# A change to a kernel

A Trainium2 kernel in Tile for eight cores. Each change is traced through the code before it is run; then its result is given, and at the end why.

## The reference

~~~python
import numpy as np
import jax
import jax.numpy as jnp
def _softmax(x, axis=-1):
    return jax.nn.softmax(x, axis=axis)
def _gelu(x):
    return jax.nn.gelu(x, approximate=True)
def _silu(x):
    return jax.nn.silu(x)
def _sigmoid(x):
    return jax.nn.sigmoid(x)
def _layernorm(x, axis=-1, eps=1e-5):
    m = jnp.mean(x, axis=axis, keepdims=True)
    v = jnp.var(x, axis=axis, keepdims=True)
    return (x - m) / jnp.sqrt(v + eps)
def _scatter_add(tgt, idx, src, axis=0):
    return tgt.at[idx].add(src)
def _segment_sum(src, seg, n):
    return jax.ops.segment_sum(src, seg, n)
kernel_name = 'mk_conv_seq_d1_conv_nchw512_be1c3b'
def setup_float32(seed: int = 0):
    np.random.seed(seed)
    _w = jnp.asarray
    def _rec_inputs():
        import jax
        import jax.numpy as jnp
        _gk = jax.random.key(0)
        x = 7.22e-05 + 1 * jax.random.normal(jax.random.fold_in(_gk, 1), (16, 512, 32, 32), jnp.float32)
        return x
    x = _rec_inputs()
    def _L0_conv_setup():
        import jax, jax.numpy as jnp
        import numpy as np
        EPS_W = 0.0001
        EPS_PIX = 1e-08
        B_CONTRIB = 0.3
        def normalize_weight(w, eps=EPS_W):
            O = w.shape[0]
            fan_in = w.size // O
            wf = w.reshape(O, fan_in)
            n = jnp.linalg.norm(wf, axis=1, keepdims=True)
            alpha = np.float32(np.sqrt(1.0 / fan_in, dtype=np.float32))
            return (wf / (eps + alpha * n)).reshape(w.shape)
        def pixnorm(x, eps=EPS_PIX):
            return x / jnp.sqrt(jnp.mean(x * x, axis=-1, keepdims=True) + eps)
        key = jax.random.key(0)
        k1, k2, k3 = jax.random.split(key, 3)
        B, C, H, W = (16, 512, 32, 32)
        x = jax.random.normal(k1, (B, C, H, W), dtype=jnp.float32)
        w_proj = jax.random.normal(k2, (3 * C, C, 1, 1), dtype=jnp.float32)
        w_out = jax.random.normal(k3, (C, C, 1, 1), dtype=jnp.float32)
        return {'x': x, 'w_proj': w_proj, 'w_out': w_out}
    _L0_conv_all = _L0_conv_setup()
    _L0_conv_in = {k: v for k, v in _L0_conv_all.items() if k in ('w_proj', 'w_out', )}
    del _L0_conv_all
    return {
        "x": x,
        "L0_conv_w_proj": _L0_conv_in["w_proj"],
        "L0_conv_w_out": _L0_conv_in["w_out"],
    }
def reference_float32(x, L0_conv_w_proj, L0_conv_w_out):
    import jax
    import jax.numpy as jnp
    def _L0_conv_ref(x, w_proj, w_out):
        import jax, jax.numpy as jnp
        import numpy as np
        EPS_W = 0.0001
        EPS_PIX = 1e-08
        B_CONTRIB = 0.3
        def normalize_weight(w, eps=EPS_W):
            O = w.shape[0]
            fan_in = w.size // O
            wf = w.reshape(O, fan_in)
            n = jnp.linalg.norm(wf, axis=1, keepdims=True)
            alpha = np.float32(np.sqrt(1.0 / fan_in, dtype=np.float32))
            return (wf / (eps + alpha * n)).reshape(w.shape)
        def pixnorm(x, eps=EPS_PIX):
            return x / jnp.sqrt(jnp.mean(x * x, axis=-1, keepdims=True) + eps)
        B, C, H, W = x.shape
        N = H * W
        d_k = 64
        n_heads = C // d_k
        scale = np.float32(1.0 / np.sqrt(np.sqrt(d_k)))
        fan_in = np.float32(np.sqrt(C, dtype=np.float32))
        wp = normalize_weight(w_proj)[:, :, 0, 0] / fan_in
        wo = normalize_weight(w_out)[:, :, 0, 0] / fan_in
        xf = x.reshape(B, C, N)
        h = jnp.einsum('oc,bcn->bno', wp, xf)
        qkv = h.reshape(B, N, n_heads, 3 * d_k)
        q, k, v = jnp.split(qkv, 3, axis=-1)
        q = pixnorm(q) * scale
        k = pixnorm(k) * scale
        v = pixnorm(v)
        attn = jnp.einsum('bihd,bjhd->bijh', q, k)
        attn = jax.nn.softmax(attn, axis=2)
        res = jnp.einsum('bijh,bjhd->bihd', attn, v)
        res = res.reshape(B, N, C)
        res = jnp.einsum('oc,bnc->bon', wo, res).reshape(B, C, H, W)
        a_c = np.float32(1.0 - B_CONTRIB)
        b_c = np.float32(B_CONTRIB)
        div = np.float32(np.sqrt(a_c * a_c + b_c * b_c, dtype=np.float32))
        return (a_c * x + b_c * res) / div
    def _gn(v, G=32, eps=1e-5):
        B_, C_, H_, W_ = v.shape
        g = v.reshape(B_, G, C_ // G, H_, W_)
        m = jnp.mean(g, axis=(2, 3, 4), keepdims=True)
        s = jnp.var(g, axis=(2, 3, 4), keepdims=True)
        return ((g - m) / jnp.sqrt(s + eps)).reshape(v.shape)
    def _ln_c(v, eps=1e-6):
        m = jnp.mean(v, axis=1, keepdims=True)
        s = jnp.var(v, axis=1, keepdims=True)
        return (v - m) / jnp.sqrt(s + eps)
    def _ln_t(v, eps=1e-5):
        m = jnp.mean(v, axis=-1, keepdims=True)
        s = jnp.var(v, axis=-1, keepdims=True)
        return (v - m) / jnp.sqrt(s + eps)
    def _to_tokens(v):
        B_, C_, H_, W_ = v.shape
        return v.reshape(B_, C_, H_ * W_).transpose(0, 2, 1)
    def _from_tokens(t, like):
        B_, C_, H_, W_ = like.shape
        return t.transpose(0, 2, 1).reshape(B_, C_, H_, W_)
    x = _L0_conv_ref(x, L0_conv_w_proj, L0_conv_w_out)
    return x
_drawn_inputs = setup_float32
def setup_float32(seed=0):
    import zlib
    import numpy as np
    out = dict(_drawn_inputs(seed))
    spreads = {}
    factors = {}
    for name, (base, spread) in spreads.items():
        noise = np.random.default_rng([zlib.crc32(name.encode()), seed]).standard_normal(out[name].shape)
        drawn = base * np.exp(spread * noise) if base else spread * noise
        out[name] = jnp.asarray(drawn.astype(out[name].dtype))
    for name, factor in factors.items():
        out[name] = (out[name] * factor).astype(out[name].dtype)
    return out
def setup_inputs():
    return {k: jnp.asarray(v).astype(jnp.bfloat16) for k, v in setup_float32(0).items()}
def reference(**inputs):
    out = reference_float32(**{k: v.astype(jnp.float32) for k, v in inputs.items()})
    return jax.tree.map(lambda v: v.astype(jnp.bfloat16), out)
~~~

## The kernel

This version passes the check below.

~~~python
import heapq
import math
from collections import deque
from concourse import mybir, bass
from concourse.libnrt import PhysicalAddress, get_dma_mask_from_physical, logical_to_physical_core_id
from concourse.masks import make_identity
BF = mybir.dt.bfloat16
F32 = mybir.dt.float32
ACT = mybir.ActivationFunctionType
ALU = mybir.AluOpType
ET = mybir.EngineType
AX = mybir.AxisListType
NB, CT, NP, NQ, N = 2, 4, 4, 4, 1024
WIN, NST, NMM = 2, 2, 4
HOR, SLACK, BAL, YU, AU, AS, TU, VU, OU = 9.0, 1600.0, 5000.0, 2.2, 6.0, 0.4, 2.5, 1.6, 2.6
ORDER = [(0, p, q) for p in range(2) for q in range(NQ)]
ORDER += [(0, p, q) for p in range(2, NP) for q in range(2)]
ORDER += [(0, 2, 2), (0, 2, 3), (1, 0, 0), (0, 3, 2), (1, 1, 0), (0, 3, 3), (1, 0, 1), (1, 2, 0), (1, 3, 0)]
ORDER += [(1, p, 1) for p in range(1, NP)] + [(1, p, q) for q in range(2, NQ) for p in range(NP)]
EPS_W, EPS_PIX, B_C = 1e-4, 1e-8, 0.3
SAFE = 160.0
A_C = 1.0 - B_C
DIV = math.sqrt(A_C * A_C + B_C * B_C)
def input_shard_spec():
    return {"x": (("core_a", "core_b", "hbm"), None, None, None)}
def kernel(tc, ins, outs):
    nc = tc.nc
    x, wp, wo, out = ins["x"], ins["L0_conv_w_proj"], ins["L0_conv_w_out"], outs[0]
    PE, V, S, G = nc.tensor, nc.vector, nc.scalar, nc.gpsimd
    xv = x[:, :, :, :].rearrange("b (t p) h w -> b p t (h w)", p=128)
    ov = out[:, :, :, :].rearrange("b (t p) h w -> b t p (h w)", p=128)
    ovr = out[:, :, :, :].rearrange("(r b) c h w -> b r c (h w)", b=NB)
    wpv = wp[:, :, :, :].rearrange("(p e t d) c u v -> e d p t (c u v)", p=NP, e=2, t=3, d=64)
    wov = wo[:, :, :, :].rearrange("(t p) c u v -> p t (c u v)", p=128)
    events = [(0, 0, 4, 0, 512), (0, 0, 4, 512, 512), (1, 0, 4, 0, 256), (1, 0, 4, 256, 256), (1, 0, 4, 512, 256),
              (1, 0, 2, 768, 256), (1, 2, 2, 768, 256)]
    from contextlib import ExitStack
    with ExitStack() as es:
        pool = lambda name, bufs, **k: es.enter_context(tc.tile_pool(name=name, bufs=bufs, **k))
        cp = pool("const", 1)
        dp = pool("dram", 1, space=bass.MemoryType.DRAM)
        wk = pool("work", 3)
        qkp = pool("qk", 8)
        ppool = pool("probs", 4)
        ps_s = pool("ps_s", NST, space=bass.MemoryType.PSUM)
        ps_m = pool("ps_m", NMM, space=bass.MemoryType.PSUM)
        land = [dp.tile([7, nt, 128, nf], BF, name=f"land{i}") for i, (b, t0, nt, f0, nf) in enumerate(events)]
        ys = [cp.tile([128, nt, nf], BF, name=f"y{i}") for i, (b, t0, nt, f0, nf) in enumerate(events)]
        cc = es.enter_context(tc.collective(
            replica_groups=[list(range(8))], shared_outs=[l[:] for l in land], sems=len(events)))
        es.enter_context(tc.manual_schedule(engines={ET.PE, ET.Pool, ET.DVE, ET.Activation}))
        wr = cp.tile([128, NP, 3, 512], BF, name="wr")
        wor = cp.tile([128, CT, 512], BF, name="wor")
        xs = [cp.tile([128, CT, N], BF, name=f"x{b}") for b in range(NB)]
        for e, q in ((0, nc.sync), (1, nc.scalar)):
            q.dma_start(out=wr[e * 64:e * 64 + 64, 0], in_=wpv[e][:, 0])
        for f, q in ((0, nc.sync), (512, nc.scalar)):
            q.dma_start(out=xs[0][:, :, f:f + 512], in_=xv[0][:, :, f:f + 512])
        for p in range(1, NP):
            for e in range(2):
                nc.sync.dma_start(out=wr[e * 64:e * 64 + 64, p], in_=wpv[e][:, p])
        nc.sync.dma_start(out=wor[:], in_=wov)
        nc.sync.dma_start(out=xs[1][:], in_=xv[1])
        ident = cp.tile([128, 128], BF, name="ident")
        make_identity(nc, ident[:])
        epsc = cp.tile([128, 1], F32, name="epsc")
        G.memset(epsc[:], EPS_PIX)
        S.preload_act_table_set("natural_log_exp_and_others")
        warm = cp.tile([128, 512], BF, name="warm")
        V.memset(warm[:], 0.0)
        pw = ps_s.tile([128, 2, 2, 256], F32, name="st")
        for i in range(18):
            PE.matmul(pw[:, i % 2].rearrange("p a b -> p (a b)"), warm[:, 0:128], warm[:], start=True, stop=True)
        ev, seq = [], [0]
        free, ready = dict(ACT=0.0, DVE=0.0, POOL=0.0), dict(ACT=[], DVE=[], POOL=[])
        done, mm, nm = {}, [0.0] * NMM, [0]
        def push(t, chain):
            if chain:
                seq[0] += 1
                heapq.heappush(ev, (t, seq[0], chain))
        def drain_events(t):
            while True:
                best = (ev[0][0], "") if ev else (1e30, "")
                for eng, q in ready.items():
                    while q and q[0][3][0] is None:
                        heapq.heappop(q)
                    if q:
                        best = min(best, (max(free[eng], q[0][4]), eng)) if len(q) == 1 else \
                            min(best, (max(free[eng], min(z[4] for z in q)), eng))
                if best[0] > t:
                    return
                if best[1] == "":
                    t0, _, chain = heapq.heappop(ev)
                    opts, mark = chain[0][:2]
                    if isinstance(opts, (int, float)):
                        push(t0 + opts, chain[1:])
                        continue
                    prio = chain[0][2] if len(chain[0]) > 2 else 1
                    box = [chain]
                    for o in opts:
                        seq[0] += 1
                        heapq.heappush(ready[o[0]], (prio, seq[0], o, box, t0))
                    continue
                now, eng = best
                prio, _, (_, dur, emit), box, t0 = heapq.heappop(ready[eng])
                chain, box[0] = box[0], None
                e = free[eng] = max(now, t0) + dur
                emit()
                if chain[0][1] is not None:
                    chain[0][1](e)
                push(e + 60, chain[1:])
        def dn(*name):
            return lambda e: done.__setitem__(name, e + 100)
        def fr(*name):
            k = nm[0] % NMM
            nm[0] += 1
            mm[k] = 1e17
            def mark(e):
                mm[k] = e + 60
                if name:
                    done[name] = e + 100
            return mark
        wnorm = cp.tile([128, 16], F32, name="wnorm")
        wscale = cp.tile([128, 16], F32, name="wscale")
        wT = [cp.tile([128, CT, 384], BF, name=f"wT{p}") for p in range(NP)]
        woT = [cp.tile([128, CT, 128], BF, name=f"woT{c}") for c in range(CT)]
        def w_prep(srcs, col, mul, names, t0):
            n, left, ws_ = len(srcs), [len(srcs)], wscale[:, col:col + len(srcs)]
            def square(i, act):
                sq = wk.tile([128, 512], BF, name="wsa" if act else "wsv", bufs=1)
                acc = wnorm[:, col + i:col + i + 1]
                if act:
                    S.activation(sq[:], srcs[i], ACT.Square, accum_out=acc)
                else:
                    V.scalar_tensor_tensor(out=sq[:], in0=srcs[i], scalar=1.0, in1=srcs[i], op0=ALU.mult, op1=ALU.mult,
                                           accum_out=acc)
            def root():
                S.activation(ws_, wnorm[:, col:col + n], ACT.Ln)
                S.activation(ws_, ws_, ACT.Exp, scale=0.5)
            def inv():
                V.tensor_scalar(ws_, ws_, EPS_W * math.sqrt(512.0), 1.0 / mul, op0=ALU.add, op1=ALU.mult)
                V.reciprocal(ws_, ws_)
            def scale(i):
                scaled[names[i]] = wk.tile([128, 512], BF, name="ws", bufs=4)
                V.tensor_scalar(scaled[names[i]][:], srcs[i], wscale[:, col + i:col + i + 1], None, op0=ALU.mult)
            def last(e):
                left[0] -= 1
                if not left[0]:
                    push(e + 60, [([("ACT", 200, root)], None), ([("DVE", 200, inv)], None)] +
                         [([("DVE", 260, lambda i=i: scale(i))], dn("s", *names[i])) for i in range(n)])
            for i in range(n):
                push(t0, [([("ACT", 620, lambda i=i: square(i, True)), ("DVE", 600, lambda i=i: square(i, False))], last)])
        scaled = {}
        def w_transpose(name, dst):
            pt = ps_m.tile([128, CT, 128], BF, name="pt", tag="mm")
            for c in range(CT):
                PE.transpose(pt[:, c, :], scaled[name][:, c * 128:c * 128 + 128], ident[:])
            return [([("DVE", 331, lambda: V.tensor_copy(dst, pt[:])), ("ACT", 500, lambda: S.copy(dst, pt[:]))], fr(*name), 0)]
        safe = [cp.tile([128, 32], BF, name=f"safe{b}") for b in range(NB)]
        for b in range(NB):
            G.memset(safe[b][:], 1.0)
        ones = cp.tile([128, 128], BF, name="ones")
        G.memset(ones[:], 1.0)
        bad = [cp.tile([1, 1], mybir.dt.int32, name=f"bad{b}") for b in range(NB)]
        keep = [cp.tile([128, 1], mybir.dt.uint8, name=f"keep{b}") for b in range(NB)]
        bad_reg = {}
        def flag(b):
            pf = ps_m.tile([128, 32], F32, name="pf", tag="mm")
            PE.matmul(pf[:], ones[:], safe[b][:], start=True, stop=True)
            def low():
                lo = wk.tile([128, 1], F32, name="lo")
                V.tensor_reduce(lo[:], pf[:], axis=AX.X, op=ALU.min)
                V.tensor_scalar(bad[b][:], lo[0:1, :], 127.5, None, op0=ALU.is_lt)
                V.tensor_scalar(keep[b][:], lo[:], 127.5, None, op0=ALU.is_ge)
            return [([("DVE", 200, low)], fr("F", b), 0)]
        def load_flag(b):
            bad_reg[b] = nc.values_load(bad[b][0:1, 0:1], engines=[ET.PE, ET.Activation, ET.DVE, ET.Pool, ET.SP])
            done["FL", b] = 0.0
            return []
        def guard(b):
            with tc.If(bad_reg[b] > 0):
                st = ps_m.tile([128, 512], F32, name="st", tag="mm")
                with tc.For_i(0, 8) as it:
                    for p in range(NP):
                        attention_with_max(b, p, it * 128, st)
            done["G", b] = 0.0
            return [([("DVE", 300, lambda: None)], fr(), 0)]
        def attention_with_max(b, p, i0, st):
            qkT, ve = qkv[b, p]["qkT"], qkv[b, p]["ve"]
            of = wk.tile([128, 128], BF, name="of", bufs=1)
            qf = wk.tile([128, 128], BF, name="qf", bufs=1)
            V.tensor_copy(qf[:], qkT[:, 0, bass.ds(i0, 128)])
            for e in range(2):
                sl = slice(e * 64, e * 64 + 64)
                def rows(k):
                    PE.matmul(st[:], qf[sl, :], qkT[sl, 1, k * 512:k * 512 + 512], start=True, stop=True)
                mx = wk.tile([128, 8], F32, name="mx", bufs=1)
                for k in range(2):
                    rows(k)
                    V.tensor_reduce(mx[:, k:k + 1], st[:], axis=AX.X, op=ALU.max)
                V.tensor_tensor(mx[:, 2:3], mx[:, 0:1], mx[:, 1:2], op=ALU.max)
                V.tensor_scalar(mx[:, 3:4], mx[:, 2:3], -0.125, None, op0=ALU.mult)
                pr = wk.tile([128, 1024], BF, name="pr", bufs=1)
                prT = wk.tile([128, 2, 512], BF, name="prT", bufs=1)
                for k in range(2):
                    rows(k)
                    S.activation(pr[:, k * 512:k * 512 + 512], st[:], ACT.Exp, bias=mx[:, 3:4], scale=0.125,
                                 accum_out=mx[:, 4 + k:5 + k])
                for k in range(2):
                    for j in range(4):
                        PE.matmul(st[:, j * 128:j * 128 + 128], pr[:, k * 512 + j * 128:k * 512 + j * 128 + 128], ident[:],
                                  start=True, stop=True)
                    V.tensor_copy(prT[:, k, :], st[:])
                for j in range(8):
                    PE.matmul(st[:, 0:64], prT[:, j // 4, j % 4 * 128:j % 4 * 128 + 128], ve[:, j, e, 0:64],
                              start=j == 0, stop=j == 7)
                V.tensor_tensor(mx[:, 6:7], mx[:, 4:5], mx[:, 5:6], op=ALU.add)
                V.reciprocal(mx[:, 7:8], mx[:, 6:7])
                V.tensor_scalar(of[:, e * 64:e * 64 + 64], st[:, 0:64], mx[:, 7:8], None, op0=ALU.mult)
            PE.matmul(st[:, 0:128], of[:], ident[:], start=True, stop=True)
            V.tensor_copy(oT[b][:, p, bass.ds(i0, 128)], st[:, 0:128])
        qkv = {}
        def qkv_proj(b, p, t):
            if t == 0:
                d = dict(
                    raw=wk.tile([128, 8, 384], BF, name="raw"), ve=qkp.tile([128, 8, 2, 65], BF, name="ve"),
                    qkT=qkp.tile([128, 2, N], BF, name="qkT"), ms=wk.tile([128, 8, 6], F32, name="ms"),
                    r=wk.tile([128, 8, 6], BF, name="r"), qkn=wk.tile([128, 8, 256], BF, name="qkn", bufs=2))
                qkv[b, p] = d
                G.memset(d["ve"][:, :, :, 64:65], 1.0)
            d = qkv[b, p]
            raw, ms, r = d["raw"], d["ms"], d["r"]
            pm = ps_m.tile([128, 384], F32, name="pm", tag="mm")
            for c in range(CT):
                PE.matmul(pm[:], xs[b][:, c, t * 128:t * 128 + 128], wT[p][:, c, :], start=c == 0, stop=c == CT - 1)
            chain = [([("DVE", 465, lambda: V.tensor_copy(raw[:, t, :], pm[:])),
                       ("ACT", 500, lambda: S.copy(raw[:, t, :], pm[:]))], fr(), 0)]
            if t % 2:
                two = raw[:, t - 1:t + 1, :]
                sq = [None]
                def square(act):
                    sq[0] = wk.tile([128, 2, 384], BF, name="sq")
                    if act:
                        S.activation(sq[0][:], two, ACT.Square)
                    else:
                        G.tensor_tensor(sq[0][:], two, two, op=ALU.mult)
                chain.append(([("ACT", 750, lambda: square(True)), ("POOL", 1600, lambda: square(False))], None))
                chain.append(([("DVE", 865, lambda: V.tensor_reduce(
                    ms[:, t - 1:t + 1, :], sq[0][:].rearrange("p t (s d) -> p t s d", d=64), axis=AX.X, op=ALU.add))],
                    dn("R", b, p, t)))
            if t % 4 == 3:
                hs = slice(t - 3, t + 1)
                rw = raw[:, hs, :].rearrange("p t (s d) -> p t s d", d=64)
                def root():
                    ln = wk.tile([128, 4, 6], F32, name="ln")
                    S.activation(ln[:], ms[:, hs, :], ACT.Ln, bias=epsc[:, 0:1], scale=1.0 / 64)
                    S.activation(r[:, hs, :], ln[:], ACT.Exp, scale=-0.5)
                def check():
                    c1 = wk.tile([128, 8, 4], F32, name="c1")
                    c2 = wk.tile([128, 8, 4], BF, name="c2")
                    G.tensor_tensor(c1[:], ms[:, :, 0:4], r[:, :, 0:4], op=ALU.mult)
                    G.tensor_tensor(c1[:], c1[:], r[:, :, 0:4], op=ALU.mult)
                    G.tensor_scalar(c2[:], c1[:], SAFE, None, op0=ALU.is_le)
                    G.tensor_tensor(safe[b][:], safe[b][:], c2[:].rearrange("p t s -> p (t s)"), op=ALU.mult)
                def qk_(eng):
                    eng.tensor_tensor(d["qkn"][:, hs, :].rearrange("p t (s d) -> p t s d", d=64), rw[:, :, 0:4, :],
                                      r[:, hs, 0:4].unsqueeze(3).to_broadcast([128, 4, 4, 64]), op=ALU.mult)
                def v_():
                    G.tensor_tensor(d["ve"][:, hs, :, 0:64], rw[:, :, 4:6, :],
                                    r[:, hs, 4:6].unsqueeze(3).to_broadcast([128, 4, 2, 64]), op=ALU.mult)
                chain.append(([("ACT", 400, root)], None if t < 7 else lambda e: push(e + 60, [([("POOL", 500, check)], dn("C", b, p))])))
                chain.append(([("POOL", 1900, lambda: qk_(G)), ("DVE", 1140, lambda: qk_(V))], dn("A", b, p, t)))
                chain.append(([("POOL", 1000, v_)], dn("V", b, p, t // 4)))
            return chain
        def qkv_transpose(b, p, h):
            d = qkv[b, p]
            pt = ps_m.tile([128, 2, 512], BF, name="pt", tag="mm")
            for s_ in range(2):
                for i in range(4):
                    PE.transpose(pt[:, s_, i * 128:i * 128 + 128], d["qkn"][:, h * 4 + i, s_ * 128:s_ * 128 + 128], ident[:])
            return [([("DVE", 600, lambda: V.tensor_copy(d["qkT"][:, :, h * 512:h * 512 + 512], pt[:])),
                  ("ACT", 960, lambda: S.copy(d["qkT"][:, :, h * 512:h * 512 + 512], pt[:]))], fr("T", b, p, h), 0)]
        probs = {}
        def scores(u, jj):
            b, p, q = u
            if jj == 0:
                probs[u] = ppool.tile([128, 4, 2, 2, 256], BF, name="P")
            qkT = qkv[b, p]["qkT"]
            st = ps_s.tile([128, 2, 2, 256], F32, name="st")
            for k in range(2):
                j = 2 * jj + k
                for e in range(2):
                    sl = slice(e * 64, e * 64 + 64)
                    PE.matmul(st[:, e, k, :], qkT[sl, 1, j * 128:j * 128 + 128], qkT[sl, 0, q * 256:q * 256 + 256],
                              start=True, stop=True)
            return st
        def exps(u, jj, st):
            S.activation(probs[u][:, jj], st[:], ACT.Exp, scale=0.125)
        oall = {}
        oT = [cp.tile([128, NP, N], BF, name=f"oT{b}") for b in range(NB)]
        po_ = {}
        def av(u, j0=0, j1=8):
            b, p, q = u
            P, ve = probs[u], qkv[b, p]["ve"]
            if j0 == 0:
                po_[u] = ps_m.tile([128, 2, 2, 65], F32, name="po", tag="mm"), fr("AV", u)
            po, mark = po_[u]
            for e in range(2):
                for i in range(2):
                    for j in range(j0, j1):
                        PE.matmul(po[:, i, e, :], P[:, j // 2, e, j % 2, i * 128:i * 128 + 128], ve[:, j, e, :],
                                  start=(j == 0 if j1 - j0 == 8 else j == e == i == 0),
                                  stop=(j == 7 if j1 - j0 == 8 else j == 7 and e == i == 1))
            if j1 < 8:
                return []
            def norm():
                oall[u] = wk.tile([128, 2, 2, 64], BF, name="oall", bufs=5)
                rl = wk.tile([128, 2, 2], F32, name="rl")
                V.reciprocal(rl[:], po[:, :, :, 64])
                V.tensor_tensor(oall[u][:], po[:, :, :, 0:64], rl[:].unsqueeze(3).to_broadcast([128, 2, 2, 64]), op=ALU.mult)
            return [([("DVE", 450, norm)], mark, 0)]
        def o_transpose(us):
            pt = ps_m.tile([128, len(us), 256], BF, name="pt", tag="mm")
            for k, u in enumerate(us):
                for i in range(2):
                    PE.transpose(pt[:, k, i * 128:i * 128 + 128], oall[u][:, i].rearrange("p e d -> p (e d)"), ident[:])
            b, p, q = us[0]
            if len(us) == 1:
                dst, src = oT[b][:, p, q * 256:q * 256 + 256], pt[:, 0, :]
            elif us[1][2] == q:
                dst, src = oT[b][:, p:p + 2, q * 256:q * 256 + 256], pt[:]
            else:
                dst, src = oT[b][:, p, q * 256:q * 256 + 512].rearrange("p (a f) -> p a f", a=2), pt[:]
            m = fr()
            def mark(e):
                m(e)
                for u in us:
                    done["OT", u] = e + 100
            if ("G", b) in done:
                return [([("DVE", 70 + 270 * len(us), lambda: V.copy_predicated(
                    dst, keep[b][:].unsqueeze(2).to_broadcast([128, len(us), 256]) if len(us) > 1 else
                    keep[b][:].to_broadcast([128, 256]), src))], mark, 0)]
            return [([("DVE", 70 + 131 * len(us), lambda: V.tensor_copy(dst, src)),
                      ("ACT", 130 + 215 * len(us), lambda: S.copy(dst, src))], mark, 0)]
        pm_ = {}
        def out_proj(b, q, ch, p0=0, p1=NP):
            if p0 == 0:
                pm_[b, q, ch] = ps_m.tile([128, 2, 256], F32, name="pm", tag="mm"), fr("Y", b, q, ch)
            pm, mark = pm_[b, q, ch]
            for c in range(2):
                for p in range(p0, p1):
                    PE.matmul(pm[:, c, :], woT[2 * ch + c][:, p, :], oT[b][:, p, q * 256:q * 256 + 256], start=p == 0 and (p1 - p0 == NP or c == 0),
                              stop=p == NP - 1 and (p1 - p0 == NP or c == 1))
            if p1 < NP:
                return []
            for n, (eb, t0, nt, f0, nf) in enumerate(events):
                if eb == b and t0 <= 2 * ch < t0 + nt and f0 <= q * 256 < f0 + nf:
                    break
            dst = ys[n][:, 2 * ch - t0:2 * ch - t0 + 2, q * 256 - f0:q * 256 - f0 + 256]
            def res():
                V.scalar_tensor_tensor(out=dst, in0=xs[b][:, 2 * ch:2 * ch + 2, q * 256:q * 256 + 256], scalar=A_C / DIV,
                                       in1=pm[:], op0=ALU.mult, op1=ALU.add)
            chain = [([("DVE", 598, res)], mark, 0)]
            if 2 * ch + 2 == t0 + nt and q * 256 + 256 == f0 + nf:
                m0 = mark
                chain[0] = (chain[0][0], lambda e: (m0(e), print("EVENT", n, e, flush=True)), 0)
                if n < len(events) - 2:
                    chain.append(([("POOL", 500, lambda: send(n))], None))
                    chain.append((8500 if n < 2 else 5500, None))
                    chain.append(([("POOL", 500, lambda: receive(n))], None))
                elif n == len(events) - 1:
                    chain.append(([("POOL", 500, last_pieces)], None))
            return chain
        first = [True]
        def store_own(n, q):
            b, t0, nt, f0, nf = events[n]
            q.dma_start(out=ov[b, t0:t0 + nt, :, f0:f0 + nf].rearrange("t p f -> p t f"), in_=ys[n][:])
        def store_others(n, q, arm):
            b, t0, nt, f0, nf = events[n]
            ld, sem = land[n], cc.sems[n]
            tot = 0
            for rr in range(1, 8):
                ph = logical_to_physical_core_id(arm.logical + rr, 0)
                tot += get_dma_mask_from_physical(ph, arm.pa.phys).bit_count()
            cc.wait_inc(sem, tot, acquire=[ld[:]])
            q.dma_start(out=ovr[b, 1:8, t0 * 128:(t0 + nt) * 128, f0:f0 + nf], in_=ld.rearrange("r t p f -> r (t p) f"))
        def remote(n, arm):
            r = arm.logical % 8
            pa = PhysicalAddress.from_phys(logical_to_physical_core_id(arm.logical - r, 0))
            mask = get_dma_mask_from_physical(arm.pa.phys, pa.phys)
            cc.remote_dma(land[n][r - 1].rearrange("t p f -> p t f"), ys[n][:], remote_sem=cc.sems[n],
                          pid=pa.pnc, routing_id=pa.rid, dma_engine_mask=mask)
        def send(n):
            for arm in tc.SwitchCoreId([ET.Pool, ET.SP], n=128):
                if arm.logical % 8 == 0:
                    if first[0]:
                        cc.wait_entry_barrier(synchronizes=[land[n][:]])
                    store_own(n, nc.sync)
                else:
                    remote(n, arm)
            first[0] = False
        def receive(n):
            for arm in tc.SwitchCoreId([ET.Pool, ET.SP], n=128):
                if arm.logical % 8 == 0:
                    store_others(n, nc.sync, arm)
        def last_pieces():
            n = len(events) - 2
            for arm in tc.SwitchCoreId([ET.Pool, ET.SP, ET.Activation], n=128):
                if arm.logical % 8 == 0:
                    store_own(n, nc.sync)
                    store_own(n + 1, nc.scalar)
                    store_others(n, nc.sync, arm)
                    store_others(n + 1, nc.scalar, arm)
                else:
                    remote(n, arm)
                    remote(n + 1, arm)
        units = ORDER
        pos = {u: n for n, u in enumerate(units)}
        first_use = {}
        for n, (b, p, q) in enumerate(units):
            first_use.setdefault((b, p), n)
        work = []
        def add(urg, cost, needs, name, emit):
            work.append((urg, len(work), cost, needs, name, emit))
        for (b, p), n in first_use.items():
            if b == 0:
                for t in range(3):
                    add(n - 8.0, 264, [("s", "w", p, t)], ("w", p, t),
                        lambda p=p, t=t: w_transpose(("w", p, t), wT[p][:, :, t * 128:t * 128 + 128]))
            for t in range(8):
                add(n - AU + AS * t - 9 * (n == 0), 790, [("w", p, t) for t in range(3)], ("A", b, p, t),
                    lambda b=b, p=p, t=t: qkv_proj(b, p, t))
            for h in range(2):
                add(n - TU - 9 * (n == 0), 528, [("A", b, p, 4 * h + 3)], ("T", b, p, h), lambda b=b, p=p, h=h: qkv_transpose(b, p, h))
        for c in range(CT):
            add(13, 264, [("s", "wo", c)], ("wo", c), lambda c=c: w_transpose(("wo", c), woT[c][:]))
        end = units[-1]
        for n, u in enumerate(units):
            b, p, q = u
            need = [("V", b, p, 0), ("V", b, p, 1)]
            if u == end:
                add(n + 1.5, 792, [("P3", u)] + need, ("AVA", u), lambda u=u: av(u, 0, 6))
                add(n + 1.6, 264, [("P", u)], ("AVB", u), lambda u=u: av(u, 6, 8))
            else:
                add(n + VU, 1056, [("P", u)] + need, ("AV", u), lambda u=u: av(u))
        pairs = [[(0, p, q), (0, p, q + 1)] for p in range(NP) for q in (0, 2)]
        pairs += [[(1, p, q), (1, p + 1, q)] for q in range(NQ) for p in (0, 2)]
        pairs[-1:] = [[u] for u in pairs[-1]]
        for us in pairs:
            add(max(pos[u] for u in us) + OU, 132 * len(us), [("AV", u) for u in us], ("OT", us), lambda us=us: o_transpose(us))
        for b in range(NB):
            first_y = min(max(pos[b, p, q] for p in range(NP)) for q in range(NQ))
            add(first_y - 1, 60, [("C", b, p) for p in range(NP)], ("F", b), lambda b=b: flag(b))
            add(first_y - 0.5, 100, [("F", b)], ("FL", b), lambda b=b: load_flag(b))
            add(first_y + YU - 0.3, 1800, [("FL", b)], ("G", b), lambda b=b: guard(b))
        for b in range(NB):
            for q in range(NQ):
                last = max(pos[b, p, q] for p in range(NP))
                for ch in range(2):
                    w = [("wo", c) for c in range(2 * ch, 2 * ch + 2)]
                    f = lambda *a, b=b, q=q, ch=ch: out_proj(b, q, ch, *a)
                    if (b, q) == (1, NQ - 1):
                        add(last + 1.55, 788, [("G", b)] + [("OT", (b, p, q)) for p in range(NP - 1)] + w, ("YA", b, q, ch), lambda f=f: f(0, NP - 1))
                        add(last + 3.2, 263, [("OT", (b, NP - 1, q))], ("YB", b, q, ch), lambda f=f: f(NP - 1, NP))
                    else:
                        add(last + YU, 1050, [("G", b)] + [("OT", (b, p, q)) for p in range(NP)] + w, ("Y", b, q, ch), f)
        work.sort(key=lambda w: w[:2])
        st_free, ns, backlog, act_end = [0.0] * NST, 0, [0], [0.0]
        tiles = deque((u, jj) for u in units for jj in range(4))
        for p, t0 in enumerate((4100.0, 8000.0, 22000.0, 40000.0)):
            w_prep([wr[:, p, t_, :] for t_ in range(3)], 3 * p, 1.0, [("w", p, t_) for t_ in range(3)], t0)
        w_prep([wor[:, c, :] for c in range(CT)], 12, B_C / DIV, [("wo", c) for c in range(CT)], 55000.0)
        t = 5000.0
        while work or tiles:
            drain_events(t)
            cur = pos[tiles[0][0]] if tiles else 99
            def start(need):
                return max([done.get(z, 1e18) for z in need], default=0.0)
            def pick(t, cur):
                for i, w in enumerate(work):
                    if w[0] > cur + HOR:
                        break
                    if start(w[3]) <= t and (w[4][0] in ("AVB", "YB", "FL") or mm[nm[0] % NMM] <= t):
                        return i
                return None
            if tiles:
                n, tl = 0, list(tiles)[:WIN]
                for i, (u, jj) in enumerate(tl):
                    b, p, q = u
                    need = [("T", b, p, 0), ("T", b, p, 1)]
                    if jj == 0 and pos[u] >= 4:
                        need.append(("AV", units[pos[u] - 4]))
                    if start(need) <= t and st_free[(ns + i) % NST] <= t + 108:
                        n += 1
                    else:
                        break
                hungry = max(act_end[0] - t, 0) + 904 * backlog[0] < SLACK
                rem = sum(w[2] for w in work) + (263 + 108) * len(tiles)
                want = min(len(tl), WIN if rem > 904 * len(tiles) + BAL else 1)
                if n >= want and (hungry or pick(t, cur) is None):
                    t += 108
                    for i in range(n):
                        u, jj = tiles.popleft()
                        print("MODEL", 4, t, "S", u, jj, flush=True)
                        st = scores(u, jj)
                        t += 263
                        backlog[0] += 1
                        def mark(e, u=u, jj=jj, k=ns % NST):
                            st_free[k] = e + 100
                            backlog[0] -= 1
                            act_end[0] = e
                            if jj >= 2:
                                done["P3" if jj == 2 else "P", u] = e + 150
                        st_free[ns % NST] = 1e17
                        ns += 1
                        push(t + 150, [([("ACT", 904, lambda u=u, jj=jj, st=st: exps(u, jj, st))], mark, 0)])
                    t += 108
                    continue
            best = pick(t, cur)
            if best is None:
                t += 25
                if t > 1e6:
                    raise RuntimeError(f"no work can start: {[w[4] for w in work[:8]]} {tiles}")
                continue
            urg, _, cost, needs, name, emit = work.pop(best)
            print("MODEL", dict(w=4, wo=4, A=4, T=8, AV=32, AVA=24, AVB=8, F=1, FL=0, G=0, OT=2 * (len(name[1]) if name[0] == "OT" else 0), Y=8, YA=6, YB=2)[name[0]], t, name, flush=True)
            t += cost
            push(t + 60, emit())
        drain_events(1e9)
~~~

## The check

Each version is built for the chip and then run in the instruction-level simulator with its race detector on. The run must end, and the outputs must be finite and agree with the reference within bounds. A version can fail by a data race, a semaphore race, a deadlock, NaN or inf, wrong values, a read of memory that it has not written, or a refusal by the build. The simulator fills memory that was never written with NaN and refuses most reads of bytes that still belong to an earlier tile. Tile gives a tile its slot at its first write; tiles of one tag take their slots in the order in which the code first writes them, while other ready work may be reordered; a deadlock over slots is found when the kernel is built.

## Change 1, to the kernel above

~~~diff
--- before.py
+++ after.py
@@ -12,11 +12,13 @@
 AX = mybir.AxisListType
 NB, CT, NP, NQ, N = 2, 4, 4, 4, 1024
 WIN, NST, NMM = 2, 2, 4
-HOR, SLACK, BAL, YU, AU, AS, TU, VU, OU = 9.0, 1600.0, 5000.0, 2.2, 6.0, 0.4, 2.5, 1.6, 2.6
-ORDER = [(0, p, q) for p in range(2) for q in range(NQ)]
-ORDER += [(0, p, q) for p in range(2, NP) for q in range(2)]
-ORDER += [(0, 2, 2), (0, 2, 3), (1, 0, 0), (0, 3, 2), (1, 1, 0), (0, 3, 3), (1, 0, 1), (1, 2, 0), (1, 3, 0)]
-ORDER += [(1, p, 1) for p in range(1, NP)] + [(1, p, q) for q in range(2, NQ) for p in range(NP)]
+HOR, SLACK, BAL, YU, AU, AS, TU, VU, OU = 27.642, 5324.478, 6888.829, -2.886, 7.161, 0.208, 8.467, 0.782, -6.806
+ORDER = [
+    (0, 0, 0), (0, 0, 1), (1, 0, 0), (0, 0, 2), (0, 1, 0), (0, 2, 1), (0, 1, 2), (0, 2, 3),
+    (0, 0, 3), (1, 1, 1), (0, 1, 1), (0, 2, 0), (0, 3, 1), (0, 3, 0), (0, 1, 3), (0, 3, 3),
+    (1, 1, 0), (0, 3, 2), (0, 2, 2), (1, 2, 0), (1, 2, 1), (1, 0, 1), (1, 3, 1), (1, 3, 0),
+    (1, 2, 2), (1, 3, 2), (1, 0, 2), (1, 1, 2), (1, 0, 3), (1, 1, 3), (1, 2, 3), (1, 3, 3),
+]
 EPS_W, EPS_PIX, B_C = 1e-4, 1e-8, 0.3
 SAFE = 160.0
 A_C = 1.0 - B_C
@@ -45,7 +47,6 @@
         ps_s = pool("ps_s", NST, space=bass.MemoryType.PSUM)
         ps_m = pool("ps_m", NMM, space=bass.MemoryType.PSUM)
         land = [dp.tile([7, nt, 128, nf], BF, name=f"land{i}") for i, (b, t0, nt, f0, nf) in enumerate(events)]
-        ys = [cp.tile([128, nt, nf], BF, name=f"y{i}") for i, (b, t0, nt, f0, nf) in enumerate(events)]
         cc = es.enter_context(tc.collective(
             replica_groups=[list(range(8))], shared_outs=[l[:] for l in land], sems=len(events)))
         es.enter_context(tc.manual_schedule(engines={ET.PE, ET.Pool, ET.DVE, ET.Activation}))
@@ -61,6 +62,13 @@
                 nc.sync.dma_start(out=wr[e * 64:e * 64 + 64, p], in_=wpv[e][:, p])
         nc.sync.dma_start(out=wor[:], in_=wov)
         nc.sync.dma_start(out=xs[1][:], in_=xv[1])
+        space = [(wr[:].rearrange("p a b c -> p (a b c)"), 0, range(4)), (wor[:].rearrange("p a b -> p (a b)"), 0, range(4, 7))]
+        ys = []
+        for flat, o, which in space:
+            for n in which:
+                nt, nf = events[n][2], events[n][4]
+                ys.append(flat[:, o:o + nt * nf].rearrange("p (t f) -> p t f", t=nt))
+                o += nt * nf
         ident = cp.tile([128, 128], BF, name="ident")
         make_identity(nc, ident[:])
         epsc = cp.tile([128, 1], F32, name="epsc")
@@ -223,9 +231,9 @@
         def qkv_proj(b, p, t):
             if t == 0:
                 d = dict(
-                    raw=wk.tile([128, 8, 384], BF, name="raw"), ve=qkp.tile([128, 8, 2, 65], BF, name="ve"),
+                    raw=wk.tile([128, 8, 384], BF, name="raw", bufs=4), ve=qkp.tile([128, 8, 2, 65], BF, name="ve"),
                     qkT=qkp.tile([128, 2, N], BF, name="qkT"), ms=wk.tile([128, 8, 6], F32, name="ms"),
-                    r=wk.tile([128, 8, 6], BF, name="r"), qkn=wk.tile([128, 8, 256], BF, name="qkn", bufs=2))
+                    r=wk.tile([128, 8, 6], BF, name="r"), qkn=wk.tile([128, 8, 256], BF, name="qkn", bufs=3))
                 qkv[b, p] = d
                 G.memset(d["ve"][:, :, :, 64:65], 1.0)
             d = qkv[b, p]
@@ -314,7 +322,7 @@
             if j1 < 8:
                 return []
             def norm():
-                oall[u] = wk.tile([128, 2, 2, 64], BF, name="oall", bufs=5)
+                oall[u] = wk.tile([128, 2, 2, 64], BF, name="oall", bufs=10)
                 rl = wk.tile([128, 2, 2], F32, name="rl")
                 V.reciprocal(rl[:], po[:, :, :, 64])
                 V.tensor_tensor(oall[u][:], po[:, :, :, 0:64], rl[:].unsqueeze(3).to_broadcast([128, 2, 2, 64]), op=ALU.mult)
@@ -374,7 +382,7 @@
         first = [True]
         def store_own(n, q):
             b, t0, nt, f0, nf = events[n]
-            q.dma_start(out=ov[b, t0:t0 + nt, :, f0:f0 + nf].rearrange("t p f -> p t f"), in_=ys[n][:])
+            q.dma_start(out=ov[b, t0:t0 + nt, :, f0:f0 + nf].rearrange("t p f -> p t f"), in_=ys[n])
         def store_others(n, q, arm):
             b, t0, nt, f0, nf = events[n]
             ld, sem = land[n], cc.sems[n]
@@ -388,7 +396,7 @@
             r = arm.logical % 8
             pa = PhysicalAddress.from_phys(logical_to_physical_core_id(arm.logical - r, 0))
             mask = get_dma_mask_from_physical(arm.pa.phys, pa.phys)
-            cc.remote_dma(land[n][r - 1].rearrange("t p f -> p t f"), ys[n][:], remote_sem=cc.sems[n],
+            cc.remote_dma(land[n][r - 1].rearrange("t p f -> p t f"), ys[n], remote_sem=cc.sems[n],
                           pid=pa.pnc, routing_id=pa.rid, dma_engine_mask=mask)
         def send(n):
             for arm in tc.SwitchCoreId([ET.Pool, ET.SP], n=128):
@@ -422,16 +430,20 @@
         work = []
         def add(urg, cost, needs, name, emit):
             work.append((urg, len(work), cost, needs, name, emit))
+        prior = []
         for (b, p), n in first_use.items():
             if b == 0:
                 for t in range(3):
                     add(n - 8.0, 264, [("s", "w", p, t)], ("w", p, t),
                         lambda p=p, t=t: w_transpose(("w", p, t), wT[p][:, :, t * 128:t * 128 + 128]))
             for t in range(8):
-                add(n - AU + AS * t - 9 * (n == 0), 790, [("w", p, t) for t in range(3)], ("A", b, p, t),
+                free_ = [("T", *prior[-3], h) for h in range(2)] if len(prior) > 2 else []
+                free_ += [("V", *prior[-4], 1)] if len(prior) > 3 else []
+                add(n - AU + AS * t - 9 * (n == 0), 790, [("w", p, t) for t in range(3)] + free_, ("A", b, p, t),
                     lambda b=b, p=p, t=t: qkv_proj(b, p, t))
             for h in range(2):
                 add(n - TU - 9 * (n == 0), 528, [("A", b, p, 4 * h + 3)], ("T", b, p, h), lambda b=b, p=p, h=h: qkv_transpose(b, p, h))
+            prior.append((b, p))
         for c in range(CT):
             add(13, 264, [("s", "wo", c)], ("wo", c), lambda c=c: w_transpose(("wo", c), woT[c][:]))
         end = units[-1]
@@ -470,7 +482,7 @@
         for p, t0 in enumerate((4100.0, 8000.0, 22000.0, 40000.0)):
             w_prep([wr[:, p, t_, :] for t_ in range(3)], 3 * p, 1.0, [("w", p, t_) for t_ in range(3)], t0)
         w_prep([wor[:, c, :] for c in range(CT)], 12, B_C / DIV, [("wo", c) for c in range(CT)], 55000.0)
-        t = 5000.0
+        t, kept = 5000.0, [0]
         while work or tiles:
             drain_events(t)
             cur = pos[tiles[0][0]] if tiles else 99
@@ -480,6 +492,8 @@
                 for i, w in enumerate(work):
                     if w[0] > cur + HOR:
                         break
+                    if w[4][0] in ("AV", "AVA") and kept[0] > 9:
+                        continue
                     if start(w[3]) <= t and (w[4][0] in ("AVB", "YB", "FL") or mm[nm[0] % NMM] <= t):
                         return i
                 return None
@@ -523,6 +537,7 @@
                     raise RuntimeError(f"no work can start: {[w[4] for w in work[:8]]} {tiles}")
                 continue
             urg, _, cost, needs, name, emit = work.pop(best)
+            kept[0] += {"AV": 1, "AVA": 1, "OT": -len(name[1]) if name[0] == "OT" else 0}.get(name[0], 0)
             print("MODEL", dict(w=4, wo=4, A=4, T=8, AV=32, AVA=24, AVB=8, F=1, FL=0, G=0, OT=2 * (len(name[1]) if name[0] == "OT" else 0), Y=8, YA=6, YB=2)[name[0]], t, name, flush=True)
             t += cost
             push(t + 60, emit())
~~~

### Trace

1. The diff in order:
- Constants: `HOR` 9 → 27.642, `YU` 2.2 → -2.886, `TU`, `VU`, `OU` and others, and a permuted `ORDER`. These decide the order in which work is emitted on PE, DVE, ACT and Pool.
- `ys`: seven own tiles become views into `wr` and `wor`.
- Tag `raw` 3 → 4 slots, `qkn` 2 → 3, `oall` 5 → 10.
- `store_own` and `remote` take `ys[n]`, which is now an AP.
- `free_`/`prior`: new needs of the "A" work.
- `kept`: a cap on AV work that is not yet transposed.

2. Sizes of the views. Events 0..3 need 2048 + 2048 + 1024 + 1024 = 6144 elements, and `wr` holds 4·3·512 = 6144. Events 4..6 need 1024 + 512 + 512 = 2048, and `wor` holds 4·512 = 2048. Both fit exactly, so nothing is out of bounds.

3. SBUF in bytes per partition: `ys` gave back 16384; `raw` adds 6144, `qkn` 4096 and `oall` 5·512 = 2560. The net is -3584, so the total falls below that of the version that fits.

4. Are the weights still needed when a view is written? `res` for b=0 runs only with the need `("OT", (0, p, q))` for all p. That goes back through AV, T and A to `("w", p, t)` for every p, hence to every `scale(i)` that reads `wr`. Views 4..6 lie over `wor`. Y(1,2,0) writes columns 0..511 (c=0) and needs `("wo", 0)`. Y(1,3,0) writes columns 1024..1535 (c=2) while needing only wo 0 and 1, but it is the last q, long after the preparation at 55000. The accesses go through one tile, so Tile orders write after read as the code emits them.

5. Slots of `qkn` and `raw`. First uses run (0,0), (1,0), (0,1), (0,2), (1,1), (0,3), (1,2), (1,3). The fourth, (0,2), needs T of (0,0); the fifth, (1,1), needs T of (1,0) and V of (0,0). (1,1) may start before (0,2), since w for p=2 comes at 22000. Then `qkn` holds at most (0,1), (0,2), (1,1), which is three, and `raw` at most four. `ms` and `r` keep 3 slots: `check` and `v_` of the older group enter the Pool queue before any Pool work of the newer one, and equal priorities go by `seq`. No cycle appears there.

6. Can `kept[0] > 9` stop everything? It stops AV at ten. After positions 0..7 the open halves are (1,0,0), (0,0,2), (0,1,0), (0,2,1), (0,1,2), (0,2,3): six. Position 8 closes one and position 9 opens one. Only four units can be in flight (`pos[u] >= 4` needs the AV four earlier), so ten unmatched halves do not arise. OT stays available.

7. The guard may come earlier: G has urgency 12 - 2.886 - 0.3 = 8.8 and needs only FL. F needs only C, so the guard might be emitted before the last T or V. It runs only if `bad_reg > 0`. Here `ms·r²` is about 64, under `SAFE = 160`, so the branch is not taken and no values suffer.

8. Is each event sent only when its view is complete? The trigger is `if 2 * ch + 2 == t0 + nt and q * 256 + 256 == f0 + nf:`, that is, the Y of the highest q and highest ch. Nothing counts the other pieces. This relies on Y being emitted in ascending q. Event 0, `(0, 0, 4, 0, 512)`, covers q=0 and q=1 and fires on Y(0,1,1). Event 1, `(0, 0, 4, 512, 512)`, covers q=2 and q=3 and fires on Y(0,3,1).

9. Urgency of Y is `last + YU` with `last = max(pos[b, p, q] for p ...)`. In the old ORDER these rose with q. In the new one, for b=0:
- q=0: positions 0, 4, 11, 13, so 13 and urgency 10.1.
- q=1: positions 1, 10, 5, 12, so 12 and urgency 9.1.
- q=2: positions 3, 6, 18, 17, so 18 and urgency 15.1.
- q=3: positions 8, 14, 7, 15, so 15 and urgency 12.1.
Within both events the trigger's q now sorts first.

10. Does some need hold back the trigger's Y? `pairs` for b=0 are `[(0, p, q), (0, p, q + 1)]`, so OT finishes q=0 and q=1 together, and likewise q=2 and q=3. G is common to all four. All Ys of one event therefore become ready together, except for wo, which depends on ch and not on q. `pick` takes the lowest urgency first: Y(0,3,0), Y(0,3,1), then Y(0,2,0), Y(0,2,1).

11. Times for event 1 from the PE end of Y(0,3,1), taken as 0: `res` starts at 60 and ends at 658, and `send(1)` is ready on Pool at 718. Y(0,2,0) ends on PE at 1050 and Y(0,2,1) at 2100, so its `res` comes at 2160 or later. With DVE backed up, the last `res` still starts at least 598 after the trigger's `res` ends, against 60 for the send. Only a Pool backlog, of about 1.5 µs with DVE free and about 0.5 µs with DVE backed up, could put the send behind. Near position 18 most of Pool's projection work is past. Event 0 has the same shape, with Pool perhaps busier.

12. What follows: `store_own(1)` or `remote(1)` is emitted before the `res` of q=2. Tile orders by the emitted sequence, so the later `res` becomes a write that waits for the DMA's read. That is no race. The DMA reads `ys[1]`, whose q=2 columns are still bytes of `wr`: loaded bf16 weights, finite and written. With separate `ys` tiles those bytes would have been unwritten; the alias makes them valid data. The cores' output for b=0 then holds raw weights at those pixels, of order 1, in place of the result.

13. b=1: events 2, 3 and 4 each cover one q, and events 5 and 6 one ch each of q=3. The ch=0 piece sorts first at equal urgency. These stay sound.

14. Weighing: sizes, slots and the cap hold. The order of Y within events 0 and 1 is inverted with no line that waits for the missing half, and two events would both have to be rescued by a busy Pool queue. The forecast is finite wrong values in half of the image columns of batch 0.

Verdict before the run: it gives wrong values (chance of passing: 12 in 100).

### Result

The version gave wrong values.

~~~text
AssertionError: relative error 7.390651e-01 > 2e-2
assert 0.7390651280892232 < 0.02
~~~

## Trying a fix

Steps 8 to 12 found this: `send(0)` and `send(1)` hang on Y of q=1 and q=3, now ahead of q=0 and q=2. A quarter of the output holding unit-variance weights over a result near variance 0.845 gives sqrt(0.25·(1 + 1/0.845)), about 0.739, the reported 7.390651e-01.

~~~diff
--- before.py
+++ after.py
@@ -352,4 +352,5 @@
                       ("ACT", 130 + 215 * len(us), lambda: S.copy(dst, src))], mark, 0)]
         pm_ = {}
+        pieces = [nt // 2 * (nf // 256) for (b, t0, nt, f0, nf) in events]
         def out_proj(b, q, ch, p0=0, p1=NP):
             if p0 == 0:
@@ -369,15 +370,16 @@
                 V.scalar_tensor_tensor(out=dst, in0=xs[b][:, 2 * ch:2 * ch + 2, q * 256:q * 256 + 256], scalar=A_C / DIV,
                                        in1=pm[:], op0=ALU.mult, op1=ALU.add)
-            chain = [([("DVE", 598, res)], mark, 0)]
-            if 2 * ch + 2 == t0 + nt and q * 256 + 256 == f0 + nf:
-                m0 = mark
-                chain[0] = (chain[0][0], lambda e: (m0(e), print("EVENT", n, e, flush=True)), 0)
+            def finish(e):
+                mark(e)
+                pieces[n] -= 1
+                if pieces[n]:
+                    return
+                print("EVENT", n, e, flush=True)
                 if n < len(events) - 2:
-                    chain.append(([("POOL", 500, lambda: send(n))], None))
-                    chain.append((8500 if n < 2 else 5500, None))
-                    chain.append(([("POOL", 500, lambda: receive(n))], None))
-                elif n == len(events) - 1:
-                    chain.append(([("POOL", 500, last_pieces)], None))
-            return chain
+                    push(e + 60, [([("POOL", 500, lambda: send(n))], None), (8500 if n < 2 else 5500, None),
+                                  ([("POOL", 500, lambda: receive(n))], None)])
+                elif not any(pieces[-2:]):
+                    push(e + 60, [([("POOL", 500, last_pieces)], None)])
+            return [([("DVE", 598, res)], finish, 0)]
         first = [True]
         def store_own(n, q):
~~~

Each event counts 4, 4, 2, 2, 2, 1 and 1 pieces, and the callback after an emitted `res` counts down, so no send can precede a write of its view. `last_pieces` waits for both final events. No tile is added. The sends of events 0 and 1 move later in the Pool order, which could expose a slot or ordering fault; but the size of the error is accounted for by the two missing halves alone, so a second numeric fault is unlikely. Chance of passing: 90 in 100.

The patched version passed the check.

The run passed, which confirms that a send after the last `res` of each event cures the fault; the patched version was not run on a chip. `ORDER`, the constants and the aliased `ys` all stay. Not tested, since its branch is not taken: `guard`, which needs FL alone and may precede the last T or V; those could become needs of G.

## Why change 1 failed

Tile orders a DMA against writes as the code emits them, so an action that reads several pieces must be emitted after the last of them. The rule comes from the code. Before the change the last positions for b=0 were 10, 11, 15 and 17, rising with q, and that sort order, not a line that waits, made the trigger's piece the last. A chip would be harmed too: the built program itself sends before it computes.

The trace in hindsight. Steps 8 and 9 decided it: the single-piece trigger and the urgencies 10.1, 9.1, 15.1, 12.1, which recount correctly from `ORDER`. Step 12 named the bytes sent.

Step 11's remark that Pool's projection work is mostly past was a guess. (1,3) has urgency from 22 - 7.161 = 14.8, so some of it may still have been queued. The result speaks against a rescue: an error of the size of a full quarter of the output means that likely neither event was saved by a Pool backlog.

The patched version keeps the failing `ORDER` and its constants, the aliased `ys`, the slot counts, `free_` and `kept`, so its pass supports what steps 2 to 6 concluded under that very order.

To carry over. When a change permutes a work order or its urgencies, check every action that fires on one named last piece rather than on a count: recompute the sort keys of all pieces of that action and see that the trigger still sorts last and that no need holds another piece back past it, or let the action fire on a count of finished pieces.
